# A change to a kernel

A Trainium2 kernel in Tile for eight cores. Each change is traced through the code before it is run; then its result is given, and at the end why.

## The inputs

From the reference program:

~~~python
kernel_name = 'mk_perceiver_d1_seqx_r2_924c67'
~~~

The reference program's inputs, by name, type and shape, before any split over the cores:

~~~text
x: bfloat16 [16, 128, 512]
ctx_1024: bfloat16 [16, 2048, 512]
L0_xattn_wq: bfloat16 [512, 512]
L0_xattn_bq: bfloat16 [512]
L0_xattn_wk: bfloat16 [512, 512]
L0_xattn_bk: bfloat16 [512]
L0_xattn_wv: bfloat16 [512, 512]
L0_xattn_bv: bfloat16 [512]
L0_xattn_wo: bfloat16 [512, 512]
L0_xattn_bo: bfloat16 [512]
L0_attn_ln1_scale: bfloat16 [512]
L0_attn_ln1_bias: bfloat16 [512]
L0_attn_wq: bfloat16 [512, 16, 32]
L0_attn_wk: bfloat16 [512, 16, 32]
L0_attn_wv: bfloat16 [512, 16, 32]
L0_attn_wo: bfloat16 [16, 32, 512]
L0_attn_ln2_scale: bfloat16 [512]
L0_attn_ln2_bias: bfloat16 [512]
L0_attn_w1: bfloat16 [512, 2048]
L0_attn_b1: bfloat16 [2048]
L0_attn_w2: bfloat16 [2048, 512]
L0_attn_b2: bfloat16 [512]
L0_ffn_w_gate: bfloat16 [1408, 512]
L0_ffn_w_up: bfloat16 [1408, 512]
L0_ffn_w_down: bfloat16 [512, 1408]
~~~

## The kernel

This version passes the check below.

~~~python
import concourse.bass as bass
import concourse.tile as tile
from concourse import mybir
F32 = mybir.dt.float32
BF = mybir.dt.bfloat16
ALU = mybir.AluOpType
AF = mybir.ActivationFunctionType
AX = mybir.AxisListType
ET = mybir.EngineType
ALLC = ("core_a", "core_b", "hbm")
GROUPS = [list(range(8))]
NB = 2
S = 2048
SCALE = 1.0 / (32.0 ** 0.5)
C6 = (1.0 / 6.0) * (1.0 + 2.0 ** -22)
def input_shard_spec():
    return {
        "x": (ALLC, None, None),
        "ctx_1024": (ALLC, None, None),
        "L0_ffn_w_gate": (ALLC, None),
        "L0_ffn_w_up": (ALLC, None),
        "L0_ffn_w_down": (ALLC, None),
    }
def kernel(tc, ins, outs):
    nc = tc.nc
    out = outs[0]
    V, A, P, T, SY = nc.vector, nc.scalar, nc.gpsimd, nc.tensor, nc.sync
    from contextlib import ExitStack
    with ExitStack() as st:
        sb = st.enter_context(tc.sbuf_pool(name="sb", bufs=1))
        sb2 = st.enter_context(tc.sbuf_pool(name="sb2", bufs=2))
        sbc = st.enter_context(tc.sbuf_pool(name="sbc", bufs=8))
        ps_s = st.enter_context(tc.psum_pool(name="ps_s", bufs=1))
        ps_o = st.enter_context(tc.psum_pool(name="ps_o", bufs=2))
        ps_w = st.enter_context(tc.psum_pool(name="ps_w", bufs=2))
        att = ExitStack()
        sb3 = att.enter_context(tc.sbuf_pool(name="sb3", bufs=2))
        sb4 = att.enter_context(tc.sbuf_pool(name="sb4", bufs=1))
        tp = [None, None]
        ms = st.enter_context(tc.manual_schedule(engines={ET.PE, ET.Activation, ET.DVE, ET.Pool}))
        ident = sb.tile([128, 128], BF, name="ident")
        P.memset(ident[:], 1.0)
        P.affine_select(out=ident[:], in_=ident[:], compare_op=ALU.is_equal, fill=0.0, base=0,
                        pattern=[[-1, 128]], channel_multiplier=1)
        mhalf = sb.tile([128, 2], F32, name="mhalf")
        P.memset(mhalf[:], -0.5)
        nmask = sb.tile([128, 128], BF, name="nmask")
        P.memset(nmask[:], 0.0)
        P.affine_select(out=nmask[:], in_=nmask[:], compare_op=ALU.is_ge, fill=-1e30, base=0,
                        pattern=[[1, 128]], channel_multiplier=-1)
        VVt = [sb4.tile([128, 4, 16, 33], BF, name=f"VV{i}") for i in range(2)]
        for t in VVt:
            P.memset(t[:, :, :, 32:33], 1.0)
        xs = sb.tile([128, NB, 512], BF, name="xs")
        ctx_raw = []
        def load_ctx(n, split=1):
            src = ins["ctx_1024"][n // 4, :, :].rearrange("(p n) h -> p n h", n=16)
            t = sbc.tile([128, 4, 512], BF, name="ctxraw")
            w = 4 // split
            c = n % 4
            for i in range(split):
                SY.dma_start(out=t[:, i * w:(i + 1) * w, :], in_=src[:, c * 4 + i * w:c * 4 + (i + 1) * w, :])
            ctx_raw.append(t)
        def load_w(key, rr=None):
            t = sb.tile([128, 4, 512], BF, name=dict(L0_attn_wo="w_L0_xattn_wq").get(key, "w_" + key))
            ap = ins[key]
            flat = ap.rearrange(rr) if rr else ap
            SY.dma_start(out=t[:], in_=flat.rearrange("(k p) n -> p k n", p=128))
            return t
        A.dma_start(out=xs[:], in_=ins["x"][:, :, :].rearrange("b p h -> p b h"))
        load_ctx(0, 2)
        rows = sb.tile([44, 128], BF, name="rows")
        r0 = 0
        OFF = {}
        for key, nr in [("L0_xattn_bq", 4), ("L0_xattn_bk", 4), ("L0_xattn_bv", 4), ("L0_attn_ln1_scale", 4),
                        ("L0_attn_ln1_bias", 4), ("L0_attn_ln2_scale", 4), ("L0_attn_ln2_bias", 4), ("L0_attn_b1", 16)]:
            A.dma_start(out=rows[r0:r0 + nr, :], in_=ins[key][:].rearrange("(g p) -> g p", p=128))
            OFF[key] = r0
            r0 += nr
        wk = load_w("L0_xattn_wk")
        wq = load_w("L0_xattn_wq")
        wv = load_w("L0_xattn_wv")
        for n in range(1, 4):
            load_ctx(n)
        wsh = sb.tile([128, 4096], BF, name="gat")
        gsh = wsh[0:88, 0:1024].rearrange("p (j h) -> p j h", j=2)
        ush = wsh[0:88, 1024:2048].rearrange("p (j h) -> p j h", j=2)
        dsh = wsh[0:64, 2048:3456]
        SY.dma_start(out=gsh, in_=ins["L0_ffn_w_gate"][:, :].rearrange("(p j) h -> p j h", j=2))
        SY.dma_start(out=ush, in_=ins["L0_ffn_w_up"][:, :].rearrange("(p j) h -> p j h", j=2))
        SY.dma_start(out=dsh, in_=ins["L0_ffn_w_down"][:, :])
        load_ctx(4)
        load_ctx(5)
        wo = load_w("L0_xattn_wo")
        bo_b = sb.tile([128, 512], BF, name="bo_b")
        SY.dma_start(out=bo_b[:], in_=ins["L0_xattn_bo"][:].unsqueeze(0).broadcast_to([128, 512]))
        b2_b = sb.tile([128, 512], BF, name="b2_b")
        SY.dma_start(out=b2_b[:], in_=ins["L0_attn_b2"][:].unsqueeze(0).broadcast_to([128, 512]))
        aq = load_w("L0_attn_wq", "d h m -> d (h m)")
        ak = load_w("L0_attn_wk", "d h m -> d (h m)")
        av = load_w("L0_attn_wv", "d h m -> d (h m)")
        load_ctx(6)
        load_ctx(7)
        ao = load_w("L0_attn_wo", "h m d -> (h m) d")
        w1, w2 = [], []
        for c in range(4):
            t = sbc.tile([128, 4, 512], BF, name="ctxraw")
            SY.dma_start(out=t[:], in_=ins["L0_attn_w1"][:, c * 512:(c + 1) * 512].rearrange("(k p) n -> p k n", p=128))
            w1.append(t)
        for c in range(4):
            t = sbc.tile([128, 4, 512], BF, name="ctxraw")
            SY.dma_start(out=t[:], in_=ins["L0_attn_w2"][c * 512:(c + 1) * 512, :].rearrange("(k p) n -> p k n", p=128))
            w2.append(t)
        cols = sb.tile([128, 44], F32, name="cols")
        def col(key, i):
            o = OFF[key] + i
            return cols[:, o:o + 1]
        def ln_stats(src, tag):
            st6 = sb2.tile([128, 6], F32, name="st6")
            V.bn_stats(st6[:], src)
            mv = sb2.tile([128, 2], F32, name="mv")
            V.bn_aggr(mv[:], st6[:])
            return mv
        def rstd_of(mv, specs, tag):
            n = len(specs)
            ve = sb2.tile([128, n], F32, name="ve")
            for i, (m, a) in enumerate(specs):
                V.tensor_scalar(out=ve[:, i:i + 1], in0=mv[:, 1:2], scalar1=m, scalar2=a, op0=ALU.mult, op1=ALU.add)
            r = sb2.tile([128, n], F32, name="rstd")
            P.tensor_tensor(out=r[:], in0=ve[:], in1=mhalf[:, 0:n], op=ALU.pow)
            return r
        def quant_scale(src, npart, n):
            nb = n // 16
            s3 = src.rearrange("p (b k) -> p b k", k=16)
            am = sb2.tile([npart, nb], F32, name="q_am")
            V.tensor_reduce(out=am[:], in_=s3, axis=AX.X, op=ALU.max, apply_absolute_value=True)
            sc = sb2.tile([npart, nb], F32, name="q_sc")
            V.tensor_scalar(out=sc[:], in0=am[:], scalar1=C6, scalar2=1e-12, op0=ALU.mult, op1=ALU.max)
            inv = sb2.tile([npart, nb], F32, name="q_inv")
            V.reciprocal(inv[:], sc[:])
            bc = lambda t: t[:].unsqueeze(2).broadcast_to([npart, nb, 16])
            return s3, bc(sc), bc(inv)
        def quant(src, npart, n, dst, a, m):
            s3, sc, inv = quant_scale(src, npart, n)
            a3 = a.rearrange("p (b k) -> p b k", k=16)
            V.tensor_tensor(out=a3, in0=s3, in1=inv, op=ALU.mult)
            A.activation(out=m, in_=a, func=AF.Abs, scale=4194304.0)
            V.scalar_tensor_tensor(out=a, in0=m, scalar=6291456.0, in1=a, op0=ALU.max, op1=ALU.add)
            V.scalar_tensor_tensor(out=a, in0=m, scalar=6291456.0, in1=a, op0=ALU.max, op1=ALU.subtract)
            V.scalar_tensor_tensor(out=dst.rearrange("p (b k) -> p b k", k=16), in0=a3, scalar=-1.0,
                                   in1=sc, op0=ALU.mult, op1=ALU.mult)
        def quant_pool(src, npart, n, dst, a, m):
            s3, sc, inv = quant_scale(src, npart, n)
            a3 = a.rearrange("p (b k) -> p b k", k=16)
            P.tensor_tensor(out=a3, in0=s3, in1=inv, op=ALU.mult)
            A.activation(out=m, in_=a, func=AF.Abs, scale=4194304.0)
            P.tensor_scalar(out=m, in0=m, scalar1=6291456.0, scalar2=None, op0=ALU.max)
            P.tensor_tensor(out=a, in0=a, in1=m, op=ALU.add)
            P.tensor_tensor(out=a, in0=a, in1=m, op=ALU.subtract)
            P.tensor_tensor(out=dst.rearrange("p (b k) -> p b k", k=16), in0=a3, in1=sc, op=ALU.mult)
        QT, xnTs, xns = [None, None], [None, None], [None, None]
        def q_ln(b):
            mv = ln_stats(xs[:, b, :], "q")
            r = rstd_of(mv, [(1.0, 1e-5)], "q")
            xn = xns[b] = sb2.tile([128, 512], BF, name="xn")
            V.tensor_scalar(out=xn[:], in0=xs[:, b, :], scalar1=mv[:, 0:1], scalar2=r[:, 0:1], op0=ALU.subtract, op1=ALU.mult)
        def q_tr(b):
            p = ps_w.tile([128, 4, 128], BF, name="pw")
            for i in range(4):
                T.transpose(p[:, i, :], xns[b][:, i * 128:(i + 1) * 128], ident[:])
            xnTs[b] = sb2.tile([128, 4, 128], BF, name="xnT")
            V.tensor_copy(xnTs[b][:], p[:])
        def q_mm(b):
            pq = ps_w.tile([128, 4, 128], F32, name="pw")
            for g in range(4):
                for k in range(4):
                    T.matmul(pq[:, g, :], lhsT=wq[:, k, g * 128:(g + 1) * 128], rhs=xnTs[b][:, k, :], start=(k == 0), stop=(k == 3))
            QT[b] = sb.tile([128, 4, 128], BF, name=f"QT{b}")
            for g in range(4):
                V.tensor_scalar(out=QT[b][:, g, :], in0=pq[:, g, :], scalar1=col("L0_xattn_bq", g), scalar2=None, op0=ALU.add)
        KTs, VVs, cTs, Os = {}, {}, {}, [None, None]
        def pT(n, hp):
            def f():
                if hp == 0:
                    cTs[n] = sb3.tile([128, 4, 512], BF, name="ctxT")
                p = ps_w.tile([128, 2, 512], BF, name="pw")
                for hh in range(2):
                    for j in range(4):
                        T.transpose(p[:, hh, j * 128:(j + 1) * 128],
                                    ctx_raw[n][:, j, (hp * 2 + hh) * 128:(hp * 2 + hh + 1) * 128], ident[:])
                V.tensor_copy(cTs[n][:, hp * 2:hp * 2 + 2, :], p[:])
            return f
        def pK(n, g):
            def f():
                if g == 0:
                    KTs[n] = sb3.tile([128, 4, 512], BF, name="KT")
                p = ps_w.tile([128, 512], F32, name="pw")
                for k in range(4):
                    T.matmul(p[:], lhsT=wk[:, k, g * 128:(g + 1) * 128], rhs=cTs[n][:, k, :], start=(k == 0), stop=(k == 3))
                V.tensor_scalar(out=KTs[n][:, g, :], in0=p[:], scalar1=col("L0_xattn_bk", g), scalar2=None, op0=ALU.add)
            return f
        def pV(n, j):
            def f():
                VVs[n] = VVt[n % 2]
                p = ps_w.tile([128, 512], F32, name="pw")
                for k in range(4):
                    T.matmul(p[:], lhsT=cTs[n][:, k, j * 128:(j + 1) * 128], rhs=wv[:, k, :], start=(k == 0), stop=(k == 3))
                src = p[:].rearrange("p (h d) -> p h d", d=32)
                if j % 2 == 0:
                    V.tensor_copy(VVs[n][:, j, :, 0:32], src)
                else:
                    A.copy(VVs[n][:, j, :, 0:32], src)
            return f
        def pieces(n):
            t = [pT(n + 1, 0), pT(n + 1, 1)] if n < 7 else []
            k = [pK(n, g) for g in range(4)]
            v = [pV(n, j) for j in range(4)]
            return k + [v[0]] + t[:1] + v[1:3] + t[1:] + v[3:]
        def scores(n, j):
            b = n // 4
            sps = ps_s.tile([128, 4, 512], F32, name="S")
            for g in range(4):
                for r in range(4):
                    T.matmul(sps[:, r, g * 128:(g + 1) * 128], lhsT=KTs[n][32 * r:32 * r + 32, g, j * 128:j * 128 + 128],
                             rhs=QT[b][32 * r:32 * r + 32, g, :], start=True, stop=True)
            pr = sb3.tile([128, 4, 4, 128], BF, name="Pr")
            A.activation(out=pr[:].rearrange("p r g q -> p r (g q)"), in_=sps[:], func=AF.Exp, scale=SCALE)
            return pr
        def pv(n, j, pr):
            b, kt = n // 4, (n % 4) * 4 + j
            if kt == 0:
                Os[b] = [ps_o.tile([128, 512], F32, name="Ob") for _ in range(2)]
            O = Os[b]
            for r in range(4):
                for g in range(4):
                    h = 4 * g + r
                    slot = r * 4 + g
                    o = O[slot // 8][:, (slot % 8) * 33:(slot % 8) * 33 + 33]
                    T.matmul(o, lhsT=pr[:, r, g, :], rhs=VVs[n][:, j, h, :], start=(kt == 0 and slot % 8 == 0), stop=(kt == 15),
                             skip_group_check=True)
        def heads_out(O, dst):
            d5 = dst.rearrange("p (g r d) -> p r g d", g=4, r=4)
            for bk in range(2):
                o4 = O[bk][:, 0:264].rearrange("p (s d) -> p s d", d=33)
                rl = sb2.tile([128, 8], F32, name="rl")
                V.reciprocal(rl[:], o4[:, :, 32])
                for rr in range(2):
                    V.tensor_tensor(out=d5[:, bk * 2 + rr], in0=o4[:, rr * 4:rr * 4 + 4, 0:32],
                                    in1=rl[:, rr * 4:rr * 4 + 4].unsqueeze(2).broadcast_to([128, 4, 32]), op=ALU.mult)
        wmine = sb.tile([128, 2112], BF, name="wmine")
        wall = sb.tile([128, 8, 2112], BF, name="wall")
        def ffn_weights():
            qa = sb.tile([88, 1024], F32, name="qa_w")
            qm = sb.tile([88, 1024], F32, name="qm_w")
            jobs = [(wsh[0:88, 0:1024], 88, 1024), (wsh[0:88, 1024:2048], 88, 1024),
                    (wsh[0:64, 2048:2752], 64, 704), (wsh[0:64, 2752:3456], 64, 704)]
            for i, (qd, npt, n) in enumerate(jobs):
                yield
                s3, sc, inv = quant_scale(qd, npt, n)
                a, m = qa[0:npt, 0:n], qm[0:npt, 0:n]
                a3 = a.rearrange("p (b k) -> p b k", k=16)
                P.tensor_tensor(out=a3, in0=s3, in1=inv, op=ALU.mult)
                yield
                yield
                A.activation(out=m, in_=a, func=AF.Abs, scale=4194304.0)
                P.tensor_scalar(out=m, in0=m, scalar1=6291456.0, scalar2=None, op0=ALU.max)
                P.tensor_tensor(out=a, in0=a, in1=m, op=ALU.add)
                P.tensor_tensor(out=a, in0=a, in1=m, op=ALU.subtract)
                P.tensor_tensor(out=qd.rearrange("p (b k) -> p b k", k=16), in0=a3, in1=sc, op=ALU.mult)
            yield
            for i in range(2):
                qd = wsh[0:88, i * 1024:(i + 1) * 1024]
                dst = wmine[:, i * 704:(i + 1) * 704].rearrange("p (k c j) -> p j k c", k=4, j=2)
                for j in range(2):
                    p = ps_w.tile([128, 4, 88], BF, name="pw")
                    for k in range(4):
                        T.transpose(p[:, k, :], qd[:, j * 512 + k * 128:j * 512 + (k + 1) * 128], ident[0:88, 0:88])
                    V.tensor_copy(dst[:, j], p[:])
                    yield
            yield
            yield
            dst = wmine[:, 1408:2112].rearrange("p (i d) -> p i d", d=64)
            p = ps_w.tile([128, 11, 64], BF, name="pw")
            for i in range(11):
                T.transpose(p[:, i, :], dsh[:, i * 128:(i + 1) * 128], ident[0:64, 0:64])
            V.tensor_copy(dst, p[:])
            yield
            with tc.collective(replica_groups=GROUPS, shared_outs=[wall[:]], sems=1) as cc:
                (recv,) = cc.sems
                inc = cc.remote_dma_broadcast_einops(wall[:], wmine[:], remote_sem=recv, repeat="R p f -> S p R f")
                cc.wait_inc(recv, inc, acquire=[wall[:]])
        outs_sb = sb.tile([128, NB, 512], BF, name="outs_sb")
        sbt2 = [None, None]
        def tail(b):
            sbt = tp[b]
            cnt = [0]
            def wt(sh, dt=F32):
                cnt[0] += 1
                if b == 1 and cnt[0] % 2:
                    return ps_o.tile(sh, dt, name="Ob")
                return ps_w.tile(sh, dt, name="pw")
            def tr4(src, n=4):
                p = wt([128, n, 128], BF)
                for i in range(n):
                    T.transpose(p[:, i, :], src[:, i * 128:(i + 1) * 128], ident[:])
                return p
            def affine4(dst, p, s, o):
                for k in range(4):
                    if k % 2 == 0:
                        V.tensor_scalar(out=dst[:, k, :], in0=p[:, k, :], scalar1=col(s, k), scalar2=col(o, k), op0=ALU.mult, op1=ALU.add)
                    else:
                        A.activation(out=dst[:, k, :], in_=p[:, k, :], func=AF.Identity, scale=col(s, k), bias=col(o, k))
            ao_ = sbt.tile([128, 512], BF, name="ao_")
            heads_out(Os[b], ao_[:])
            xb = sbt.tile([128, 512], F32, name="xb")
            P.tensor_tensor(out=xb[:], in0=xs[:, b, :], in1=bo_b[:], op=ALU.add)
            yield
            p = tr4(ao_[:])
            aoT = sbt.tile([128, 4, 128], BF, name="aoT")
            for k in range(4):
                if k % 2 == 0:
                    V.tensor_scalar(out=aoT[:, k, :], in0=p[:, k, :], scalar1=col("L0_xattn_bv", k), scalar2=None, op0=ALU.add)
                else:
                    A.activation(out=aoT[:, k, :], in_=p[:, k, :], func=AF.Identity, bias=col("L0_xattn_bv", k))
            yield
            pw = wt([128, 512])
            for k in range(4):
                T.matmul(pw[:], lhsT=aoT[:, k, :], rhs=wo[:, k, :], start=(k == 0), stop=(k == 3))
            x1 = sbt.tile([128, 512], F32, name="x1")
            V.tensor_tensor(out=x1[:], in0=pw[:], in1=xb[:], op=ALU.add)
            mv = ln_stats(x1[:], "l1")
            r = rstd_of(mv, [(1.0, 1e-5), (1.0 + 1e-6, 1e-11)], "l1")
            z = sbt.tile([128, 512], BF, name="z")
            V.tensor_scalar(out=z[:], in0=x1[:], scalar1=mv[:, 0:1], scalar2=r[:, 1:2], op0=ALU.subtract, op1=ALU.mult)
            y0 = sbt.tile([128, 512], F32, name="y0")
            P.tensor_scalar(out=y0[:], in0=x1[:], scalar1=mv[:, 0:1], scalar2=r[:, 0:1], op0=ALU.subtract, op1=ALU.mult)
            base = sbt.tile([128, 512], F32, name="xb")
            P.tensor_tensor(out=base[:], in0=x1[:], in1=b2_b[:], op=ALU.add)
            yield
            p = tr4(z[:])
            zT = sbt.tile([128, 4, 128], BF, name="zT")
            affine4(zT, p, "L0_attn_ln1_scale", "L0_attn_ln1_bias")
            va = sbt.tile([128, 16, 33], BF, name="va")
            P.memset(va[:, :, 32:33], 1.0)
            yield
            qk = []
            for w, nm in ((aq, "fq"), (ak, "fk")):
                pq = wt([128, 4, 128])
                for g in range(4):
                    for k in range(4):
                        T.matmul(pq[:, g, :], lhsT=w[:, k, g * 128:(g + 1) * 128], rhs=zT[:, k, :], start=(k == 0), stop=(k == 3))
                f = sbt.tile([128, 4, 128], BF, name=nm)
                V.tensor_scalar(out=f[:], in0=pq[:], scalar1=0.0, scalar2=0.001, op0=ALU.max, op1=ALU.add)
                qk.append(f)
                yield
            fq, fk = qk
            pv_ = wt([128, 512])
            for k in range(4):
                T.matmul(pv_[:], lhsT=zT[:, k, :], rhs=av[:, k, :], start=(k == 0), stop=(k == 3))
            A.copy(va[:, :, 0:32], pv_[:].rearrange("p (h d) -> p h d", d=32))
            yield
            am = sbt.tile([128, 4, 4, 128], BF, name="am")
            if b == 1:
                sps = ps_s.tile([128, 4, 512], F32, name="S")
            for rr in range(4):
                bank = sps[:, rr, :] if b == 1 else wt([128, 512])[:]
                T.matmul(bank.rearrange("p (g q) -> p g q", g=4), lhsT=ident[:], rhs=nmask[:].unsqueeze(1).broadcast_to([128, 4, 128]),
                         start=True, stop=False, skip_group_check=True)
                for g in range(4):
                    T.matmul(bank[:, g * 128:(g + 1) * 128], lhsT=fk[32 * rr:32 * rr + 32, g, :],
                             rhs=fq[32 * rr:32 * rr + 32, g, :], start=False, stop=True, skip_group_check=True)
                dst = am[:, rr].rearrange("p g q -> p (g q)")
                if rr % 2 == 0:
                    V.tensor_scalar(out=dst, in0=bank, scalar1=0.0, scalar2=None, op0=ALU.max)
                else:
                    A.activation(out=dst, in_=bank, func=AF.Relu)
                if rr == 1:
                    yield
            yield
            O = [wt([128, 512]) for _ in range(2)]
            for rr in range(4):
                for g in range(4):
                    slot = rr * 4 + g
                    T.matmul(O[slot // 8][:, (slot % 8) * 33:(slot % 8) * 33 + 33], lhsT=am[:, rr, g, :], rhs=va[:, 4 * g + rr, :],
                             start=True, stop=True, skip_group_check=True)
            at = sbt.tile([128, 512], BF, name="ao_")
            heads_out(O, at[:])
            yield
            p = tr4(at[:])
            atT = sbt.tile([128, 4, 128], BF, name="aoT")
            V.tensor_copy(atT[:, 0:2], p[:, 0:2])
            A.copy(atT[:, 2:4], p[:, 2:4])
            yield
            pw = wt([128, 512])
            for k in range(4):
                T.matmul(pw[:], lhsT=atT[:, k, :], rhs=ao[:, k, :], start=(k == 0), stop=(k == 3))
            xa = sbt.tile([128, 512], F32, name="xa")
            V.tensor_tensor(out=xa[:], in0=pw[:], in1=y0[:], op=ALU.add)
            mv = ln_stats(xa[:], "l2")
            r = rstd_of(mv, [(1.0, 1e-6)], "l2")
            y = sbt.tile([128, 512], BF, name="z")
            V.tensor_scalar(out=y[:], in0=xa[:], scalar1=mv[:, 0:1], scalar2=r[:, 0:1], op0=ALU.subtract, op1=ALU.mult)
            P.tensor_tensor(out=base[:], in0=base[:], in1=xa[:], op=ALU.add)
            yield
            p = tr4(y[:])
            yT = sbt.tile([128, 4, 128], BF, name="zT")
            affine4(yT, p, "L0_attn_ln2_scale", "L0_attn_ln2_bias")
            yield
            u = sbt.tile([128, 16, 128], BF, name="u")
            o1 = OFF["L0_attn_b1"]
            for mq in range(4):
                pm = wt([128, 4, 128])
                for mi in range(4):
                    for k in range(4):
                        T.matmul(pm[:, mi, :], lhsT=w1[mq][:, k, mi * 128:(mi + 1) * 128], rhs=yT[:, k, :], start=(k == 0), stop=(k == 3))
                V.tensor_tensor(out=u[:, mq * 4:mq * 4 + 4, :], in0=pm[:],
                                in1=cols[:, o1 + mq * 4:o1 + mq * 4 + 4].unsqueeze(2).broadcast_to([128, 4, 128]), op=ALU.add)
                if b == 1:
                    A.activation(out=u[:, mq * 4:mq * 4 + 4, :], in_=u[:, mq * 4:mq * 4 + 4, :], func=AF.Gelu_apprx_tanh)
                yield
            if b == 0:
                A.activation(out=u[:], in_=u[:], func=AF.Gelu_apprx_tanh)
                yield
            pw = wt([128, 512])
            for m in range(16):
                T.matmul(pw[:], lhsT=u[:, m, :], rhs=w2[m // 4][:, m % 4, :], start=(m == 0), stop=(m == 15))
            x2 = sbt.tile([128, 512], F32, name="x1")
            V.tensor_tensor(out=x2[:], in0=pw[:], in1=base[:], op=ALU.add)
            mv = ln_stats(x2[:], "l3")
            r = rstd_of(mv, [(1.0, 1e-5)], "l3")
            x3 = sbt.tile([128, 512], F32, name="xb")
            V.tensor_scalar(out=x3[:], in0=x2[:], scalar1=mv[:, 0:1], scalar2=r[:, 0:1], op0=ALU.subtract, op1=ALU.mult)
            xq = sbt.tile([128, 512], BF, name="z")
            qa = sbt.tile([128, 512], F32, name="xa")
            quant(x3[:], 128, 512, xq[:], qa[:], x3[:])
            yield
            p = tr4(xq[:])
            xqT = sbt.tile([128, 4, 128], BF, name="zT")
            V.tensor_copy(xqT[:, 0:2], p[:, 0:2])
            A.copy(xqT[:, 2:4], p[:, 2:4])
            yield
            hq = sbt.tile([128, 1408], BF, name="hq")
            hqT = sbt.tile([128, 11, 128], BF, name="hqT")
            hs = {}
            ptile = ps_s.tile([128, 4, 512], F32, name="S") if b == 1 else None
            def gu_mm(rp):
                pg = ptile[:, rp, 0:352] if b == 1 else wt([128, 352])[:]
                pu = wt([128, 352])
                for k in range(4):
                    T.matmul(pg.rearrange("p (a c) -> p a c", a=2), lhsT=xqT[:, k, :], rhs=wall[:, 2 * rp:2 * rp + 2, k * 176:(k + 1) * 176], start=(k == 0), stop=(k == 3))
                for k in range(4):
                    T.matmul(pu[:].rearrange("p (a c) -> p a c", a=2), lhsT=xqT[:, k, :], rhs=wall[:, 2 * rp:2 * rp + 2, 704 + k * 176:704 + (k + 1) * 176], start=(k == 0), stop=(k == 3))
                return pg, pu
            def gu_a(rp, pg, pu):
                th = sbt2[b].tile([128, 352], F32, name="th")
                A.activation(out=th[:], in_=pg, func=AF.Tanh, scale=0.5)
                h = sbt2[b].tile([128, 352], F32, name="h")
                V.scalar_tensor_tensor(out=h[:], in0=th[:], scalar=1.0, in1=pg, op0=ALU.add, op1=ALU.mult)
                V.scalar_tensor_tensor(out=h[:], in0=h[:], scalar=0.5, in1=pu[:], op0=ALU.mult, op1=ALU.mult)
                s3, sc, inv = quant_scale(h[:], 128, 352)
                a = th[:]
                P.tensor_tensor(out=a.rearrange("p (b k) -> p b k", k=16), in0=s3, in1=inv, op=ALU.mult)
                A.activation(out=h[:], in_=a, func=AF.Abs, scale=4194304.0)
                hs[rp] = (a, h[:], sc)
            def gu_b(rp):
                a, m, sc = hs[rp]
                V.scalar_tensor_tensor(out=a, in0=m, scalar=6291456.0, in1=a, op0=ALU.max, op1=ALU.add)
                V.scalar_tensor_tensor(out=a, in0=m, scalar=6291456.0, in1=a, op0=ALU.max, op1=ALU.subtract)
                V.scalar_tensor_tensor(out=hq[:, rp * 352:(rp + 1) * 352].rearrange("p (b k) -> p b k", k=16),
                                       in0=a.rearrange("p (b k) -> p b k", k=16), scalar=-1.0, in1=sc, op0=ALU.mult, op1=ALU.mult)
            def gu_t(rp):
                done, new = rp * 352 // 128, (rp + 1) * 352 // 128
                p = tr4(hq[:, done * 128:new * 128], new - done)
                if b == 0:
                    V.tensor_copy(hqT[:, done:new, :], p[:])
                else:
                    A.copy(hqT[:, done:new, :], p[:])
            if b == 0:
                for rp in range(6):
                    gu = gu_mm(rp) if rp < 4 else None
                    if 1 <= rp <= 4:
                        gu_b(rp - 1)
                    if rp < 4:
                        gu_a(rp, *gu)
                    if rp >= 2:
                        gu_t(rp - 2)
                    yield
            else:
                gus = [gu_mm(rp) for rp in range(4)]
                for rp in range(6):
                    if rp < 4:
                        gu_a(rp, *gus[rp])
                    if 1 <= rp <= 4:
                        gu_b(rp - 1)
                    if rp >= 2:
                        gu_t(rp - 2)
            pw = wt([128, 512])
            for i in range(11):
                T.matmul(pw[:], lhsT=hqT[:, i, :], rhs=wall[:, :, 1408 + i * 64:1408 + (i + 1) * 64], start=(i == 0), stop=(i == 10))
            V.tensor_tensor(out=outs_sb[:, b, :], in0=pw[:], in1=x2[:], op=ALU.add)
            yield
        def gather_out(b):
            gat = sb.tile([128, 8, 512], BF, name="gat")
            with tc.collective(replica_groups=GROUPS, shared_outs=[gat[:]], sems=1) as cc:
                (recv,) = cc.sems
                inc = cc.remote_dma_broadcast_einops(gat[:], outs_sb[:, b, :], remote_sem=recv, repeat="R p f -> S p R f")
                cc.wait_inc(recv, inc, acquire=[gat[:]])
            SY.dma_start(out=out[:, :, :].rearrange("(r b) p h -> b p r h", b=NB)[b], in_=gat[:])
        q_ln(0)
        pt = ps_w.tile([128, 44], BF, name="pw")
        T.transpose(pt[:], rows[:], ident[0:44, 0:44])
        V.tensor_copy(cols[:], pt[:])
        pT(0, 0)()
        pT(0, 1)()
        q_tr(0)
        for g in range(4):
            pK(0, g)()
        q_mm(0)
        q_ln(1)
        fw = ffn_weights()
        tA = None
        for n in range(8):
            if n == 0:
                todo = [[pV(0, j) for j in range(4)] + [pT(1, 0), pT(1, 1)]]
                nx = pieces(1)
                todo += [nx[0:3], nx[3:6], nx[6:]]
            elif n < 7:
                nx = pieces(n + 1)
                todo = [nx[0:2], nx[2:4], nx[4:7], nx[7:]]
            else:
                todo = [[], [], [], []]
            if n == 1:
                todo[0].append(lambda: q_tr(1))
                todo[1].append(lambda: q_mm(1))
            for j in range(4):
                pr = scores(n, j)
                if tA is not None:
                    next(tA, None)
                for f in todo[j]:
                    f()
                if n < 4:
                    next(fw, None)
                pv(n, j, pr)
                if tA is not None:
                    next(tA, None)
            if n == 3:
                for _ in fw:
                    pass
                tp[0] = st.enter_context(tc.sbuf_pool(name="tpA", bufs=1, side="right"))
                sbt2[0] = st.enter_context(tc.sbuf_pool(name="tpA2", bufs=1, side="right"))
                tA = tail(0)
                next(tA)
        for _ in tA:
            pass
        att.close()
        tp[1] = st.enter_context(tc.sbuf_pool(name="tpB", bufs=1, reuse_waits="tile"))
        sbt2[1] = st.enter_context(tc.sbuf_pool(name="tpB2", bufs=2, reuse_waits="tile"))
        tB = tail(1)
        gather_out(0)
        for _ in tB:
            pass
        gather_out(1)
~~~

## The check

Each version is built for the chip and then run in the instruction-level simulator with its race detector on. The run must end, and the outputs must be finite and agree with the reference within bounds. A version can fail by a data race, a semaphore race, a deadlock, NaN or inf, wrong values, a read of memory that it has not written, or a refusal by the build. The simulator fills memory that was never written with NaN and refuses most reads of bytes that still belong to an earlier tile. Tile gives a tile its slot at its first write; tiles of one tag take their slots in the order in which the code first writes them, while other ready work may be reordered; a deadlock over slots is found when the kernel is built. The race detector takes semaphore waits and drains, with what follows from them, as order. Queue order serves between TensorE's matmuls and transposes, except in the row-tile case below; on another engine it does not order a compute instruction's write after an earlier compute instruction's read, whatever the distance. It also counts as data races, when nothing orders them, two engines on one PSUM bank and 32-partition quadrant, reads included; two matmuls from different row tiles of one tiling mode into one bank and quadrant; and two Pool instructions in which different Q7 cores both read or both write the same 16 partitions, the cores being counted from each operand's start partition. A wait on an engine's compute instruction covers its earlier compute instructions. Most reads of SBUF or PSUM bytes last written under another tensor's name are refused, padding included.

## Change 1, to the kernel above

~~~diff
--- before.py
+++ after.py
@@ -30,10 +30,10 @@
         sb = st.enter_context(tc.sbuf_pool(name="sb", bufs=1))
         sb2 = st.enter_context(tc.sbuf_pool(name="sb2", bufs=2))
         sbc = st.enter_context(tc.sbuf_pool(name="sbc", bufs=8))
-        ps_s = st.enter_context(tc.psum_pool(name="ps_s", bufs=1))
         ps_o = st.enter_context(tc.psum_pool(name="ps_o", bufs=2))
         ps_w = st.enter_context(tc.psum_pool(name="ps_w", bufs=2))
         att = ExitStack()
+        ps_s = att.enter_context(tc.psum_pool(name="ps_s", bufs=1))
         sb3 = att.enter_context(tc.sbuf_pool(name="sb3", bufs=2))
         sb4 = att.enter_context(tc.sbuf_pool(name="sb4", bufs=1))
         tp = [None, None]
@@ -140,24 +140,10 @@
             V.reciprocal(inv[:], sc[:])
             bc = lambda t: t[:].unsqueeze(2).broadcast_to([npart, nb, 16])
             return s3, bc(sc), bc(inv)
-        def quant(src, npart, n, dst, a, m):
-            s3, sc, inv = quant_scale(src, npart, n)
-            a3 = a.rearrange("p (b k) -> p b k", k=16)
-            V.tensor_tensor(out=a3, in0=s3, in1=inv, op=ALU.mult)
-            A.activation(out=m, in_=a, func=AF.Abs, scale=4194304.0)
-            V.scalar_tensor_tensor(out=a, in0=m, scalar=6291456.0, in1=a, op0=ALU.max, op1=ALU.add)
-            V.scalar_tensor_tensor(out=a, in0=m, scalar=6291456.0, in1=a, op0=ALU.max, op1=ALU.subtract)
-            V.scalar_tensor_tensor(out=dst.rearrange("p (b k) -> p b k", k=16), in0=a3, scalar=-1.0,
-                                   in1=sc, op0=ALU.mult, op1=ALU.mult)
-        def quant_pool(src, npart, n, dst, a, m):
-            s3, sc, inv = quant_scale(src, npart, n)
-            a3 = a.rearrange("p (b k) -> p b k", k=16)
-            P.tensor_tensor(out=a3, in0=s3, in1=inv, op=ALU.mult)
-            A.activation(out=m, in_=a, func=AF.Abs, scale=4194304.0)
-            P.tensor_scalar(out=m, in0=m, scalar1=6291456.0, scalar2=None, op0=ALU.max)
-            P.tensor_tensor(out=a, in0=a, in1=m, op=ALU.add)
-            P.tensor_tensor(out=a, in0=a, in1=m, op=ALU.subtract)
-            P.tensor_tensor(out=dst.rearrange("p (b k) -> p b k", k=16), in0=a3, in1=sc, op=ALU.mult)
+        def quant_fin(a, m, sc, dst, E):
+            for _ in range(2):
+                V.scalar_tensor_tensor(out=a, in0=m, scalar=6291456.0, in1=a, op0=ALU.max, op1=ALU.subtract)
+            E.tensor_tensor(out=dst.rearrange("p (b k) -> p b k", k=16), in0=a.rearrange("p (b k) -> p b k", k=16), in1=sc, op=ALU.mult)
         QT, xnTs, xns = [None, None], [None, None], [None, None]
         def q_ln(b):
             mv = ln_stats(xs[:, b, :], "q")
@@ -211,11 +197,6 @@
                 else:
                     A.copy(VVs[n][:, j, :, 0:32], src)
             return f
-        def pieces(n):
-            t = [pT(n + 1, 0), pT(n + 1, 1)] if n < 7 else []
-            k = [pK(n, g) for g in range(4)]
-            v = [pV(n, j) for j in range(4)]
-            return k + [v[0]] + t[:1] + v[1:3] + t[1:] + v[3:]
         def scores(n, j):
             b = n // 4
             sps = ps_s.tile([128, 4, 512], F32, name="S")
@@ -291,14 +272,25 @@
                 cc.wait_inc(recv, inc, acquire=[wall[:]])
         outs_sb = sb.tile([128, NB, 512], BF, name="outs_sb")
         sbt2 = [None, None]
+        ps_t = [None]
         def tail(b):
             sbt = tp[b]
             cnt = [0]
             def wt(sh, dt=F32):
                 cnt[0] += 1
-                if b == 1 and cnt[0] % 2:
+                if b == 0:
+                    return ps_w.tile(sh, dt, name="pw")
+                i = cnt[0] % 4
+                if i == 1:
                     return ps_o.tile(sh, dt, name="Ob")
-                return ps_w.tile(sh, dt, name="pw")
+                if i == 3:
+                    return ps_w.tile(sh, dt, name="pw")
+                return ps_t[0].tile(sh, dt, name="pt")
+            def warm(n):
+                if b == 1:
+                    p = wt([128, 512])
+                    for _ in range(n):
+                        T.matmul(p[:], lhsT=ident[:], rhs=wo[:, 0, :], start=True, stop=True)
             def tr4(src, n=4):
                 p = wt([128, n, 128], BF)
                 for i in range(n):
@@ -306,19 +298,24 @@
                 return p
             def affine4(dst, p, s, o):
                 for k in range(4):
-                    if k % 2 == 0:
+                    if k < 2:
                         V.tensor_scalar(out=dst[:, k, :], in0=p[:, k, :], scalar1=col(s, k), scalar2=col(o, k), op0=ALU.mult, op1=ALU.add)
                     else:
                         A.activation(out=dst[:, k, :], in_=p[:, k, :], func=AF.Identity, scale=col(s, k), bias=col(o, k))
+            def halves(dst, p):
+                V.tensor_copy(dst[:, 0:2], p[:, 0:2])
+                A.copy(dst[:, 2:4], p[:, 2:4])
+            xb = sbt.tile([128, 512], F32, name="xb")
+            P.tensor_tensor(out=xb[:], in0=xs[:, b, :], in1=bo_b[:], op=ALU.add)
+            va = sbt.tile([128, 16, 33], BF, name="va")
+            P.memset(va[:, :, 32:33], 1.0)
             ao_ = sbt.tile([128, 512], BF, name="ao_")
             heads_out(Os[b], ao_[:])
-            xb = sbt.tile([128, 512], F32, name="xb")
-            P.tensor_tensor(out=xb[:], in0=xs[:, b, :], in1=bo_b[:], op=ALU.add)
             yield
             p = tr4(ao_[:])
             aoT = sbt.tile([128, 4, 128], BF, name="aoT")
             for k in range(4):
-                if k % 2 == 0:
+                if k < 2:
                     V.tensor_scalar(out=aoT[:, k, :], in0=p[:, k, :], scalar1=col("L0_xattn_bv", k), scalar2=None, op0=ALU.add)
                 else:
                     A.activation(out=aoT[:, k, :], in_=p[:, k, :], func=AF.Identity, bias=col("L0_xattn_bv", k))
@@ -326,10 +323,12 @@
             pw = wt([128, 512])
             for k in range(4):
                 T.matmul(pw[:], lhsT=aoT[:, k, :], rhs=wo[:, k, :], start=(k == 0), stop=(k == 3))
+            warm(7)
             x1 = sbt.tile([128, 512], F32, name="x1")
             V.tensor_tensor(out=x1[:], in0=pw[:], in1=xb[:], op=ALU.add)
             mv = ln_stats(x1[:], "l1")
             r = rstd_of(mv, [(1.0, 1e-5), (1.0 + 1e-6, 1e-11)], "l1")
+            yield
             z = sbt.tile([128, 512], BF, name="z")
             V.tensor_scalar(out=z[:], in0=x1[:], scalar1=mv[:, 0:1], scalar2=r[:, 1:2], op0=ALU.subtract, op1=ALU.mult)
             y0 = sbt.tile([128, 512], F32, name="y0")
@@ -340,8 +339,6 @@
             p = tr4(z[:])
             zT = sbt.tile([128, 4, 128], BF, name="zT")
             affine4(zT, p, "L0_attn_ln1_scale", "L0_attn_ln1_bias")
-            va = sbt.tile([128, 16, 33], BF, name="va")
-            P.memset(va[:, :, 32:33], 1.0)
             yield
             qk = []
             for w, nm in ((aq, "fq"), (ak, "fk")):
@@ -360,23 +357,19 @@
             A.copy(va[:, :, 0:32], pv_[:].rearrange("p (h d) -> p h d", d=32))
             yield
             am = sbt.tile([128, 4, 4, 128], BF, name="am")
-            if b == 1:
-                sps = ps_s.tile([128, 4, 512], F32, name="S")
             for rr in range(4):
-                bank = sps[:, rr, :] if b == 1 else wt([128, 512])[:]
-                T.matmul(bank.rearrange("p (g q) -> p g q", g=4), lhsT=ident[:], rhs=nmask[:].unsqueeze(1).broadcast_to([128, 4, 128]),
+                bank = wt([128, 512])
+                T.matmul(bank[:].rearrange("p (g q) -> p g q", g=4), lhsT=ident[:], rhs=nmask[:].unsqueeze(1).broadcast_to([128, 4, 128]),
                          start=True, stop=False, skip_group_check=True)
                 for g in range(4):
                     T.matmul(bank[:, g * 128:(g + 1) * 128], lhsT=fk[32 * rr:32 * rr + 32, g, :],
                              rhs=fq[32 * rr:32 * rr + 32, g, :], start=False, stop=True, skip_group_check=True)
                 dst = am[:, rr].rearrange("p g q -> p (g q)")
                 if rr % 2 == 0:
-                    V.tensor_scalar(out=dst, in0=bank, scalar1=0.0, scalar2=None, op0=ALU.max)
+                    V.tensor_scalar(out=dst, in0=bank[:], scalar1=0.0, scalar2=None, op0=ALU.max)
                 else:
-                    A.activation(out=dst, in_=bank, func=AF.Relu)
-                if rr == 1:
-                    yield
-            yield
+                    A.activation(out=dst, in_=bank[:], func=AF.Relu)
+                yield
             O = [wt([128, 512]) for _ in range(2)]
             for rr in range(4):
                 for g in range(4):
@@ -388,19 +381,20 @@
             yield
             p = tr4(at[:])
             atT = sbt.tile([128, 4, 128], BF, name="aoT")
-            V.tensor_copy(atT[:, 0:2], p[:, 0:2])
-            A.copy(atT[:, 2:4], p[:, 2:4])
+            halves(atT, p)
             yield
             pw = wt([128, 512])
             for k in range(4):
                 T.matmul(pw[:], lhsT=atT[:, k, :], rhs=ao[:, k, :], start=(k == 0), stop=(k == 3))
+            warm(7)
             xa = sbt.tile([128, 512], F32, name="xa")
             V.tensor_tensor(out=xa[:], in0=pw[:], in1=y0[:], op=ALU.add)
             mv = ln_stats(xa[:], "l2")
             r = rstd_of(mv, [(1.0, 1e-6)], "l2")
+            P.tensor_tensor(out=base[:], in0=base[:], in1=xa[:], op=ALU.add)
+            yield
             y = sbt.tile([128, 512], BF, name="z")
             V.tensor_scalar(out=y[:], in0=xa[:], scalar1=mv[:, 0:1], scalar2=r[:, 0:1], op0=ALU.subtract, op1=ALU.mult)
-            P.tensor_tensor(out=base[:], in0=base[:], in1=xa[:], op=ALU.add)
             yield
             p = tr4(y[:])
             yT = sbt.tile([128, 4, 128], BF, name="zT")
@@ -424,39 +418,52 @@
             pw = wt([128, 512])
             for m in range(16):
                 T.matmul(pw[:], lhsT=u[:, m, :], rhs=w2[m // 4][:, m % 4, :], start=(m == 0), stop=(m == 15))
+                if m == 7:
+                    yield
+            if b == 1:
+                dm = sb2.tile([128, 1], F32, name="dm")
+                A.activation(out=dm[:], in_=cols[:, 0:1], func=AF.Silu)
+            warm(20)
             x2 = sbt.tile([128, 512], F32, name="x1")
             V.tensor_tensor(out=x2[:], in0=pw[:], in1=base[:], op=ALU.add)
             mv = ln_stats(x2[:], "l3")
             r = rstd_of(mv, [(1.0, 1e-5)], "l3")
+            yield
             x3 = sbt.tile([128, 512], F32, name="xb")
             V.tensor_scalar(out=x3[:], in0=x2[:], scalar1=mv[:, 0:1], scalar2=r[:, 0:1], op0=ALU.subtract, op1=ALU.mult)
             xq = sbt.tile([128, 512], BF, name="z")
             qa = sbt.tile([128, 512], F32, name="xa")
-            quant(x3[:], 128, 512, xq[:], qa[:], x3[:])
+            s3, sc, inv = quant_scale(x3[:], 128, 512)
+            yield
+            V.tensor_tensor(out=qa[:].rearrange("p (b k) -> p b k", k=16), in0=s3, in1=inv, op=ALU.mult)
+            A.activation(out=x3[:], in_=qa[:], func=AF.Abs, scale=4194304.0)
+            yield
+            quant_fin(qa[:], x3[:], sc, xq[:], V)
             yield
             p = tr4(xq[:])
             xqT = sbt.tile([128, 4, 128], BF, name="zT")
-            V.tensor_copy(xqT[:, 0:2], p[:, 0:2])
-            A.copy(xqT[:, 2:4], p[:, 2:4])
+            halves(xqT, p)
             yield
             hq = sbt.tile([128, 1408], BF, name="hq")
             hqT = sbt.tile([128, 11, 128], BF, name="hqT")
             hs = {}
-            ptile = ps_s.tile([128, 4, 512], F32, name="S") if b == 1 else None
             def gu_mm(rp):
-                pg = ptile[:, rp, 0:352] if b == 1 else wt([128, 352])[:]
-                pu = wt([128, 352])
-                for k in range(4):
-                    T.matmul(pg.rearrange("p (a c) -> p a c", a=2), lhsT=xqT[:, k, :], rhs=wall[:, 2 * rp:2 * rp + 2, k * 176:(k + 1) * 176], start=(k == 0), stop=(k == 3))
-                for k in range(4):
-                    T.matmul(pu[:].rearrange("p (a c) -> p a c", a=2), lhsT=xqT[:, k, :], rhs=wall[:, 2 * rp:2 * rp + 2, 704 + k * 176:704 + (k + 1) * 176], start=(k == 0), stop=(k == 3))
+                pg, pu = wt([128, 352]), wt([128, 352])
+                for p, o in ((pg, 0), (pu, 704)):
+                    for k in range(4):
+                        T.matmul(p[:].rearrange("p (a c) -> p a c", a=2), lhsT=xqT[:, k, :],
+                                 rhs=wall[:, 2 * rp:2 * rp + 2, o + k * 176:o + (k + 1) * 176], start=(k == 0), stop=(k == 3))
                 return pg, pu
             def gu_a(rp, pg, pu):
                 th = sbt2[b].tile([128, 352], F32, name="th")
-                A.activation(out=th[:], in_=pg, func=AF.Tanh, scale=0.5)
                 h = sbt2[b].tile([128, 352], F32, name="h")
-                V.scalar_tensor_tensor(out=h[:], in0=th[:], scalar=1.0, in1=pg, op0=ALU.add, op1=ALU.mult)
-                V.scalar_tensor_tensor(out=h[:], in0=h[:], scalar=0.5, in1=pu[:], op0=ALU.mult, op1=ALU.mult)
+                if b == 0:
+                    A.activation(out=th[:], in_=pg[:], func=AF.Tanh, scale=0.5)
+                    V.scalar_tensor_tensor(out=h[:], in0=th[:], scalar=1.0, in1=pg[:], op0=ALU.add, op1=ALU.mult)
+                    V.scalar_tensor_tensor(out=h[:], in0=h[:], scalar=0.5, in1=pu[:], op0=ALU.mult, op1=ALU.mult)
+                else:
+                    A.activation(out=th[:], in_=pg[:], func=AF.Silu)
+                    V.tensor_tensor(out=h[:], in0=th[:], in1=pu[:], op=ALU.mult)
                 s3, sc, inv = quant_scale(h[:], 128, 352)
                 a = th[:]
                 P.tensor_tensor(out=a.rearrange("p (b k) -> p b k", k=16), in0=s3, in1=inv, op=ALU.mult)
@@ -464,27 +471,30 @@
                 hs[rp] = (a, h[:], sc)
             def gu_b(rp):
                 a, m, sc = hs[rp]
-                V.scalar_tensor_tensor(out=a, in0=m, scalar=6291456.0, in1=a, op0=ALU.max, op1=ALU.add)
-                V.scalar_tensor_tensor(out=a, in0=m, scalar=6291456.0, in1=a, op0=ALU.max, op1=ALU.subtract)
-                V.scalar_tensor_tensor(out=hq[:, rp * 352:(rp + 1) * 352].rearrange("p (b k) -> p b k", k=16),
-                                       in0=a.rearrange("p (b k) -> p b k", k=16), scalar=-1.0, in1=sc, op0=ALU.mult, op1=ALU.mult)
+                quant_fin(a, m, sc, hq[:, rp * 352:(rp + 1) * 352], P if b == 1 and rp < 3 else V)
             def gu_t(rp):
                 done, new = rp * 352 // 128, (rp + 1) * 352 // 128
                 p = tr4(hq[:, done * 128:new * 128], new - done)
-                if b == 0:
-                    V.tensor_copy(hqT[:, done:new, :], p[:])
-                else:
-                    A.copy(hqT[:, done:new, :], p[:])
+                A.copy(hqT[:, done:new, :], p[:])
+            def down(rp, pw):
+                for i in range(rp * 352 // 128, (rp + 1) * 352 // 128):
+                    T.matmul(pw[:], lhsT=hqT[:, i, :], rhs=wall[:, :, 1408 + i * 64:1408 + (i + 1) * 64], start=(i == 0), stop=(i == 10))
             if b == 0:
                 for rp in range(6):
                     gu = gu_mm(rp) if rp < 4 else None
                     if 1 <= rp <= 4:
                         gu_b(rp - 1)
+                    yield
                     if rp < 4:
                         gu_a(rp, *gu)
                     if rp >= 2:
                         gu_t(rp - 2)
                     yield
+                pw = wt([128, 512])
+                for rp in range(4):
+                    down(rp, pw)
+                    if rp == 1:
+                        yield
             else:
                 gus = [gu_mm(rp) for rp in range(4)]
                 for rp in range(6):
@@ -494,9 +504,11 @@
                         gu_b(rp - 1)
                     if rp >= 2:
                         gu_t(rp - 2)
-            pw = wt([128, 512])
-            for i in range(11):
-                T.matmul(pw[:], lhsT=hqT[:, i, :], rhs=wall[:, :, 1408 + i * 64:1408 + (i + 1) * 64], start=(i == 0), stop=(i == 10))
+                    if rp == 2:
+                        pw = wt([128, 512])
+                    if rp >= 3:
+                        down(rp - 3, pw)
+                down(3, pw)
             V.tensor_tensor(out=outs_sb[:, b, :], in0=pw[:], in1=x2[:], op=ALU.add)
             yield
         def gather_out(b):
@@ -519,30 +531,30 @@
         q_ln(1)
         fw = ffn_weights()
         tA = None
+        def ta():
+            if tA is not None:
+                next(tA, None)
         for n in range(8):
-            if n == 0:
-                todo = [[pV(0, j) for j in range(4)] + [pT(1, 0), pT(1, 1)]]
-                nx = pieces(1)
-                todo += [nx[0:3], nx[3:6], nx[6:]]
-            elif n < 7:
-                nx = pieces(n + 1)
-                todo = [nx[0:2], nx[2:4], nx[4:7], nx[7:]]
-            else:
-                todo = [[], [], [], []]
-            if n == 1:
-                todo[0].append(lambda: q_tr(1))
-                todo[1].append(lambda: q_mm(1))
+            nk = [[], [0], [1], [2, 3]] if n < 7 else [[], [], [], []]
             for j in range(4):
                 pr = scores(n, j)
-                if tA is not None:
-                    next(tA, None)
-                for f in todo[j]:
-                    f()
+                ta()
+                pV(n, j)()
                 if n < 4:
                     next(fw, None)
+                ta()
+                if j == 0 and n < 7:
+                    pT(n + 1, 0)()
+                    pT(n + 1, 1)()
+                for g in nk[j]:
+                    pK(n + 1, g)()
+                if n == 2 and j == 0:
+                    q_tr(1)
+                if n == 2 and j == 1:
+                    q_mm(1)
+                ta()
                 pv(n, j, pr)
-                if tA is not None:
-                    next(tA, None)
+                ta()
             if n == 3:
                 for _ in fw:
                     pass
@@ -550,11 +562,12 @@
                 sbt2[0] = st.enter_context(tc.sbuf_pool(name="tpA2", bufs=1, side="right"))
                 tA = tail(0)
                 next(tA)
-        for _ in tA:
-            pass
+        left = sum(1 for _ in tA)
+        print("tail A steps left", left)
         att.close()
         tp[1] = st.enter_context(tc.sbuf_pool(name="tpB", bufs=1, reuse_waits="tile"))
         sbt2[1] = st.enter_context(tc.sbuf_pool(name="tpB2", bufs=2, reuse_waits="tile"))
+        ps_t[0] = st.enter_context(tc.psum_pool(name="ps_t", bufs=4, reuse_waits="tile"))
         tB = tail(1)
         gather_out(0)
         for _ in tB:
~~~

### Trace

1. Hunks in order.
 - `ps_s` (4 banks) moves from `st` to `att`.
 - `quant`, `quant_pool` and `pieces` go; `quant_fin` comes.
 - `wt` gains a rotation over `ps_o`, `ps_t` and `ps_w` for b=1; for b=0 it always gives `ps_w` tag `pw`, bufs=2. `warm` is new.
 - `affine4` and `aoT` split their halves differently; `xb` and `va` are made earlier.
 - New yields are set after `r` (three times), per `rr`, at `m == 7`, around `quant_fin`, between `gu_mm` and `gu_a`, and in `down`.
 - For b=1 the gate uses `AF.Silu`; a tile `dm` is added.
 - The main loop has four `ta()` calls per (n, j) and moves pV, pT, pK and q work to new places.
 - `ps_t` (bufs=4) opens after `att.close()`.

2. Is `quant_fin` the same function? Two passes of `max(m, 6291456) - a` give M - a rounded to M's grid, then M - (M - a), which is plus the rounded value. Multiplying by `sc` without the -1 gives the old result. With `E = P` the operands are `th`, `sc` and `hq`, all SBUF and starting at partition 0. This closes on values and on legality.

3. PSUM space: `ps_o` 2 + `ps_w` 2 + `ps_s` 4 = 8 banks. After `att.close()` the four `ps_s` banks go to `ps_t`. The last `S` reader is the Exp of `scores(7, 3)`, and the new pool has `reuse_waits="tile"`. It fits.

4. Tail b=1: `gus` holds 8 tiles, and eight consecutive `wt` calls give 2 Ob, 2 pw and 4 pt. The ninth, `gu_t(0)`, falls on the tag and slot of pg0, read by `gu_a(0)` before it. `pw` falls on pu0. Later ones fall on pg1, pu1 and pg2, each read earlier in program order. `down` starts at i=0 and stops at i=10 in a bank of its own. No cycle arises here. `warm` writes a tile that nobody reads, from `ident` and `wo`, both written; it is TensorE after TensorE.

5. Number the segments of tail(0), since placement now decides. Segment 0 runs at the `next(tA)` after n=3. Then S1 aoT, S2 x1 and stats, S3 z/y0/base, S4 zT, S5 fq, S6 fk, S7 va, S8 to S11 the four `rr`, S12 O, S13 atT, S14 xa, S15 y, S16 yT, S17 to S20 u, S21 gelu, S22 `pw` for m=0..7, S23 m=8..15 and x2, S24 quant_scale, S25 Abs, S26 quant_fin, S27 xqT, S28 gu_mm(0), S29 gu_a(0), S30 gu_mm(1) with gu_b(0), S31 gu_a(1), and so on. Four `ta()` per (n, j) give S1 to S16 in n=4, S17 to S32 in n=5 and S33 onward in n=6.

6. Are the weights that these segments read already loadable where the segments stand? `w1` and `w2` take tiles of `sbc`, tag `ctxraw`, bufs=8, which already carries the eight `load_ctx` tiles. The sixteenth tile is `w2[3]`. It needs the eighth release among the earlier ones. `w1[c]` and `w2[0..2]` are read again by tail(1), so they free nothing in time. Hence `w2[3]` needs `ctx_raw[7]` released, and its readers are `pT(7, 0)` and `pT(7, 1)`.

7. When does `pT(7, ...)` run? The new loop has `if j == 0 and n < 7: pT(n + 1, 0)()`, so pT(7) is issued at n=6, j=0. In the old loop `pieces(n + 1)` carried `pT(n + 2)`, so pT(7) came at n=5, and the tail took half as many steps per j.

8. When does the tail first read `w2[3]`? S22 is the second `ta()` of n=5, j=1 (S17 to S20 are j=0, S21 to S24 are j=1). S23 is the third `ta()` of that j and issues `rhs=w2[m // 4][:, m % 4, :]` for m=12..15. That is `w2[3]`, one whole n before `pT(7, 0)`.

9. Do the engines follow this order? `tc.manual_schedule(engines={ET.PE, ET.Activation, ET.DVE, ET.Pool})` names PE, so its instructions stand as the code issues them. As the Trainium skill's tensor engine page states, MATMULs start and complete in program order, and only LDWEIGHTS is pulled ahead. So the matmul for m=12 waits for the load of `w2[3]`; the load waits for the transposes of `ctx_raw[7]`; those are transposes on PE behind the matmul. The cycle is closed. `w2[2]` needs `ctx_raw[6]`, read by pT(6) at n=5, j=0, which is in time; only `w2[3]` is late.

10. A second place: `gu_mm` for b=0 takes both `pw` slots (`pg, pu = wt([128, 352]), wt([128, 352])`), and a yield now follows before `gu_a`. S28 is the fourth `ta()` of j=2, followed by `scores`, which uses `ps_s`; this one is harmless. S30 is the second `ta()` of n=5, j=3, followed by `nk[3] = [2, 3]`, so `pK(6, 2)` asks for a `pw` slot while pg and pu of rp=1 hold both. Their last readers in `gu_a(1)` come at S31, on DVE behind pK's own `V.tensor_scalar`, which waits for pK's matmul. This is another cycle. S34 repeats it at n=6, j=0, before `pT(7, 0)`.

11. S22 also holds `pw` across a yield, but only `pK(6, 0)` follows before S23, and the other slot serves it. S40 falls in n=6, j=1, at the fourth `ta()`, with scores after it, so it closes too.

12. The remaining places: `pV(n, j)` is issued before `pv(n, j, pr)`, and `cTs` and `KTs` have two buffers for n and n+1. `q_mm(1)` at n=2 precedes `scores(4, 0)`. `Silu` is among the functions the Trainium skill lists for ScalarE, and `dm` is written from `cols`, which is written first. No fault found there.

13. Weighing: two separate cycles, both following from the issue order on PE and DVE. The slot cycle over `ctxraw` is met first in the code, and the one over `pw` a little later. Both are waits for slots, which Tile finds when the kernel is built. Forecast: deadlock. The residual doubt is whether manual scheduling keeps code order strictly on these engines.

Verdict before the run: it deadlocks (chance of passing: 4 in 100).

### Result

The version deadlocked.

~~~text
concourse.bass_interp.DeadlockException: Deadlock detected!
Tile ctxraw_200 (needed by I-201, InstDMACopy from kernel.py::112) is waiting for a slot of tag 'ctxraw' (without tag= or offset=, a tile's tag is its name) of pool 'sbc' (bufs=8); all of that tag's slots are held by ctxraw_182, ctxraw_186, ctxraw_188, ctxraw_190, ctxraw_192, ctxraw_194, ctxraw_196, ctxraw_198.
If the tiles on a line above must be live at the same time, raise bufs= for their tag or give some of them another tag.
Core 0, ins I-1857, InstMatmult from kernel.py::420 deadlocked waiting for instruction I-201, InstDMACopy from kernel.py::112 to complete in instruction I-1857
Core 0, ins I-1858, InstMatmult from kernel.py::420 deadlocked waiting for instruction I-201, InstDMACopy from kernel.py::112 to complete in instruction I-1858
Core 0, ins I-1858, InstMatmult from kernel.py::420 deadlocked waiting for instruction I-1857, InstMatmult from kernel.py::420 to start in instruction I-1858
Core 0, ins I-1859, InstMatmult from kernel.py::420 deadlocked waiting for instruction I-1858, InstMatmult from kernel.py::420 to start in instruction I-1859
Core 0, ins I-1862, InstTensorTensor from kernel.py::428 deadlocked waiting for instruction I-1860, InstMatmult from kernel.py::420 to complete in instruction I-1862
Core 0, ins I-1864, InstBNStats from kernel.py::120 deadlocked waiting for instruction I-1862, InstTensorTensor from kernel.py::428 to complete in instruction I-1864
Core 0, ins I-1866, InstBNStatsAggregate from kernel.py::122 deadlocked waiting for instruction I-1864, 
~~~

## Trying a fix

Steps 8 and 9 found this: `ctxraw_200` is `w2[3]`, loaded by I-201 and awaited by I-1857 on the tensor queue. The eight slots it waits on hold `ctx_raw[7]` and seven weight tiles. A ninth slot supplies it; step 10's `pw` cycle is mended too.

~~~diff
--- before.py
+++ after.py
@@ -30,5 +30,5 @@
         sb = st.enter_context(tc.sbuf_pool(name="sb", bufs=1))
         sb2 = st.enter_context(tc.sbuf_pool(name="sb2", bufs=2))
-        sbc = st.enter_context(tc.sbuf_pool(name="sbc", bufs=8))
+        sbc = st.enter_context(tc.sbuf_pool(name="sbc", bufs=9))
         ps_o = st.enter_context(tc.psum_pool(name="ps_o", bufs=2))
         ps_w = st.enter_context(tc.psum_pool(name="ps_w", bufs=2))
@@ -485,7 +485,7 @@
                     if 1 <= rp <= 4:
                         gu_b(rp - 1)
-                    yield
                     if rp < 4:
                         gu_a(rp, *gu)
+                    yield
                     if rp >= 2:
                         gu_t(rp - 2)
~~~

With nine slots `w2[3]` needs `ctx_raw[6]` released, and `pT(6, 1)` at n=5, j=0 precedes S23. The moved yield leaves no step with both `pw` slots held, and keeps two steps per round. The added 4 KiB per partition brings the peak to about 197 KiB of roughly 208 usable. No other slot cycle shows in tail(0) or tail(1). The new Silu path and the `ps_t` reuse remain unrun, which is the main doubt. Chance of passing: 83 in 100.

The patched version passed the check.

The run confirms that both hunks together build and pass; neither was run alone, and the version was not run on a chip. The patch cures the fault. It gives up 4 KiB per partition and the step between `gu_mm` and `gu_a`. The pass shows that the pools fit, not the forecast's peak of about 197 KiB. It also answers the doubt about Silu and the `ps_t` reuse.

## Why change 1 failed

The deciding rule is from the code and the message: a tile waits for a slot of its tag, and PE keeps code order under `manual_schedule`. So the read of the newest tile must not stand before the reads that free its slot.

In the kernel before the change, `pieces(6)` gave `pT(7, ...)` at n=5, j=2 and 3, and two steps per j brought the `w2` matmuls only at n=6, j=0. There `gu_mm` and `gu_a` also shared one step.

On a chip. The build stops while the instructions are being ordered, so no program exists and nothing reaches a chip.

The trace in hindsight. The forecast was right, by the true cause: steps 6 to 9 decide it, and the segment counts hold on recount. Step 8's "one whole n before `pT(7, 0)`" is false: from n=5, j=1 to n=6, j=0 is three trips of j, not four.

The result agrees with code order on PE, which step 13 doubted: I-1858 waits for I-1857 to start. Since both add into one `pw`, that line alone does not settle the doubt.

Step 10's second cycle, over the two `pw` slots, follows from the code, but no run showed it; the message does not name it. The patched version lacks it: `gu_a(rp, *gu)` now stands before the `yield`, in the segment of `gu_mm`.

To carry over. When a change moves the last readers of an old tile later, or steps an interleaved generator faster, count the tag's slots. Check that the read of the newest tile is issued after the reads that free its slot on the same in-order engine.
